# A change to a kernel

A Trainium2 kernel in Tile. Each change is traced through the code before it is run; then its result is given, and at the end why.

## The inputs

The reference program's inputs, by name, type and shape:

~~~text
x: float32 [2, 512, 1024]
ctx_4096: float32 [2, 1024, 1024]
g_xattn: float32 [1]
g_ffn: float32 [1]
L0_xattn_x1_scale: float32 [1]
L0_xattn_x1_zp: float32 [1]
L0_xattn_x2_scale: float32 [1]
L0_xattn_x2_zp: float32 [1]
L0_ffn_router_w: float32 [1024, 16]
L0_ffn_router_b: float32 [16]
L0_ffn_router_bias: float32 [16]
L0_ffn_ew1: float32 [16, 1024, 256]
L0_ffn_eb1: float32 [16, 256]
L0_ffn_ew2: float32 [16, 1024, 256]
L0_ffn_eb2: float32 [16, 256]
L0_ffn_ew3: float32 [16, 256, 1024]
L0_ffn_eb3: float32 [16, 1024]
L0_ffn_sw1: float32 [1024, 512]
L0_ffn_sb1: float32 [512]
L0_ffn_sw2: float32 [1024, 512]
L0_ffn_sb2: float32 [512]
L0_ffn_sw3: float32 [512, 1024]
L0_ffn_sb3: float32 [1024]
~~~

## The kernel

This version passes the check below.

~~~python
from contextlib import ExitStack
import concourse.bass as bass
import concourse.tile as tile
from concourse import mybir
from concourse.bass import ds, ts
from concourse.masks import make_identity
from concourse._compat import with_exitstack
F32 = mybir.dt.float32
F32R = mybir.dt.float32r
BF16 = mybir.dt.bfloat16
U8 = mybir.dt.uint8
I32 = mybir.dt.int32
AF = mybir.ActivationFunctionType
ALU = mybir.AluOpType
AX = mybir.AxisListType
P = 128
D = 1024
KD = D // P
B = 2
S = 512
TB = S // P
NT = B * TB
E = 16
QC = 32
NQ = P // QC
G = 4
INTER = 256
EC = INTER // P
SC = 2 * INTER // P
NC = SC + 2 * EC
KH = KD // 2
EPS = 1e-5
PAD = 128
NSLAB = 17
NW2K = 7
LOWEST = -3.4028234663852886e38
LOADS = "x.1 x.3 c.0 c.1 x.2 c.2 c.3 c.4 c.5 c.6 c.7.0 c.7.1 w.1.1 x.4 b w.1.0 w.0.1 x.5 w.0.0"
START = """
bn.0.0 bn.0.1 kb.12 ag.0 qa.0.dve kb.1 bn.1.0 bn.1.1 kb.3 ag.1 qp.0 qr.0.pool qa.1.pool stage.0 kb.2 q8.0.dve.0 bn.3.0
qp.1 bn.3.1 qc.0.act.0 c8.0.0.act.0 ag.3 ld qt.0.0 qr.1.pool qa.3.pool q8.1.dve kb.3 q8.0.dve.1 qp.3 qr.3.pool
qe.0.act.0 c8.0.0.dve.1 kb.3 cc.0.0.pool.0 q8.3.dve qc.1.act cc.0.0.pool.1 c8.0.1.act cc.0.1.act qt.1 qc.0.act.1
qe.1.dve mm.0.0 bn.2.0 qc.3.pool mm.1.0 bn.2.1 ag.2 qt.3 c8.0.3.act c8.0.2.pool qa.2.pool mm.1.1 qe.3.dve mm.0.1 qp.2
cc.0.2.dve c8.0.4.dve qr.2.pool qt.0.1 cc.0.3.act c8.0.5.act cc.0.4.pool mm.3.0 mm.3.1 mm.0.2 mm.1.2 qe.0.act.1 mm.3.2
c8.0.7.act.0 mm.0.3 q8.2.dve mm.1.3 qc.2.dve cc.0.5.pool mm.3.3 c8.0.6.dve mm.1.4 c8.0.7.pool.1 cc.0.6.dve mm.3.4
mm.0.4 cc.0.7.dve.0 qt.2 lw mm.1.5 mm.1.6 mm.1.7.0 cc.0.7.dve.1 qe.2.act e.1.0 mm.0.5 mm.1.7.1 wh.1.1.0.act e.1.1
mm.0.6 mm.0.7.0 mm.3.5 mm.0.7.1 e.0.0 mm.3.6 e.0.1 sq.1.0 sq.1.1 fm.1.pool fc.1.pool mm.2.0 bn.4.0 fa.1.dve bn.4.1
fm.0.pool sq.0.0 fr.1 fc.0.dve mm.2.1 pb fn.1.0 mm.2.2 mm.2.3 mm.2.4 sq.0.1 fa.0.pool bt wh.1.0.0.act wh.1.1.1.act
fr.0 mm.2.5 px.1.0.m xx.0 xh.1.0.act fn.1.1 xd.1 px.1.1.m xh.1.1.act fn.0.0 fn.0.1 xd.0 wl.1.0.0.pool ag.4 mm.3.7.0
px.0.0 px.0.1 xl.1.0 xl.1.1 xh.0.0.act mm.2.6 xh.0.1.act mm.3.7.1 mm.2.7.1 xl.0.0 mm.2.7.0 wh.1.0.1.act xl.0.1
qa.4.dve wl.1.1.1.pool wl.1.0.1.pool um.1.0.1.0 bn.5.0 qp.4 qr.4.pool bn.5.1 e.2.0 ag.5 wh.0.0.0.act wh.0.0.1.act
um.1.0.0.0 c8.1.1.pool qn.4.dve stage.1 wh.0.1.0.act e.3.0 wh.0.1.1.act c8.1.0.act qa.5.dve q8.4.act um.1.0.0.1
um.1.0.0.2 qp.5 wl.1.1.0.dve qr.5.dve um.1.0.1.1 wl.0.0.1.dve cc.1.0.act um.0.0.0.0 um.0.0.1.0 um.1.0.1.2
wl.0.0.0.pool um.0.0.1.1 lv us.1.0 q8.5.dve um.0.0.0.1 qc.4.act wl.0.1.0.dve c8.1.2.pool qt.4 qc.5.act wl.0.1.1.dve
qe.4.act um.0.0.0.2 qt.5 us.0.0 cc.1.1.pool ug.1.0 ud.1.0 um.0.0.1.2 e.2.1 cc.1.2.act c8.1.5.act c8.1.3.pool qe.5.dve
mm.4.0 mm.5.0 cc.1.3.pool cc.1.5.act c8.1.4.dve ug.0.0 ud.0.0 c8.1.6.dve bn.6.0 cc.1.4.pool mm.4.1 c8.1.7.pool
cc.1.6.act mm.4.2 sq.2.0 mm.5.1 wh.2.0.0.act cc.1.7.pool bn.6.1 mm.4.3 bn.7.0 bn.7.1 sq.2.1 mm.5.2 mm.4.4 ag.6 ag.7
qa.7.pool wh.2.0.1.dve e.3.1 qp.7 mm.5.3 wl.2.0.1.pool qr.7.dve mm.5.4 qa.6.dve mm.5.5 qn.7.dve q8.7.act mm.4.5
wh.2.1.0.dve qp.6 mm.5.6 qc.7.act mm.4.6 mm.4.7 mm.5.7 um.2.0.0.0 fm.2.pool qr.6.pool wh.2.1.1.dve fc.2.pool fm.3.pool
e.5.0 sq.3.0 fa.2.pool um.2.0.0.1 wl.2.0.0.dve um.2.0.1.0 e.4.0 um.2.0.1.1 qt.7 fc.3.pool sq.3.1 sq.5.0 qe.7.dve
um.2.0.0.2 q8.6.dve e.5.1 mm.7.0 fr.2 mm.7.1 wl.2.1.1.dve mm.7.2 wl.2.1.0.pool mm.7.3 mm.7.4 fa.3.pool mm.7.5 qc.6.act
mm.7.6 fr.3 qt.6 sq.5.1 mm.7.7 fm.5.pool um.2.0.1.2 fc.5.pool fa.5.pool fn.2.0 qe.6.act e.4.1 fn.2.1 xd.2 us.2.0 fr.5
px.2.0.m e.7.0 mm.6.0 fn.3.1 px.2.1 sq.4.0 e.7.1 xh.2.0.act fm.4.pool mm.6.1 mm.6.2 ug.2.0 ud.2.0 sq.7.0 mm.6.3 mm.6.4
mm.6.5 fn.3.0 xd.3 px.3.0.m px.3.1 mm.6.6 sq.4.1 fn.5.1 xh.2.1.act mm.6.7 fm.7.pool xl.2.0 xh.3.0.act xx.1 fn.5.0 xd.5
xh.3.1.act rc fc.4.dve xl.2.1 fa.4.pool sq.7.1 xl.3.0 e.6.0 px.5.1.m sq.6.0 um.2.256.1.0 xl.3.1 um.1.256.0.0 e.6.1
um.2.256.0.0 fm.6.dve fc.7.pool fa.7.pool fc.6.dve fr.7 sq.6.1 fa.6.pool px.5.0 um.1.256.0.1 fn.7.0 xh.5.1.act xc.5.1
fr.4 um.1.256.0.2 fn.7.1 xd.7 fr.6 fn.4.0 fn.6.1 xh.5.0.act xc.5.0 um.2.256.0.1 um.2.256.0.2 px.7.0.m fn.4.1 xd.4
px.7.1 xl.5.0 um.1.256.1.0 xh.7.1.dve xc.7.1 um.2.256.1.1 xl.7.1 px.4.0 fn.6.0 xd.6 px.6.1 us.2.256 um.2.256.1.2
px.4.1.m xl.5.1 us.1.256 um.0.256.0.0 xh.7.0.dve xc.7.0 ug.2.256 xh.6.1.act xc.6.1 xh.4.1.act xc.4.1 xl.4.1
um.0.256.1.0 um.1.256.1.1 xl.7.0 xh.4.0.dve xc.4.0 xl.4.0 xl.6.1 px.6.0.m um.1.256.1.2 um.0.256.0.1 ug.1.256
xh.6.0.act xc.6.0 xl.6.0 um.0.256.0.2 um.0.256.1.1 um.0.256.1.2 us.0.256 ug.0.256 lz pw ud.2.256 ud.1.256 ud.0.256
"""
@with_exitstack
def flamingo_block(
    ctx: ExitStack, tc: tile.TileContext,
    x, cx, scal, rw, rvec, hbias, ew1, ew2, ew3, eb3, sw1, sw2, sw3, sb3, out,
):
    nc = tc.nc
    xf = x.rearrange("b s d -> (b s) d")
    of = out.rearrange("b s d -> (b s) d")
    wide = ctx.enter_context(tc.tile_pool(name="wide", bufs=1))
    octs = ctx.enter_context(tc.tile_pool(name="octs", bufs=14))
    slabs = ctx.enter_context(tc.tile_pool(name="slabs", bufs=NSLAB))
    const = ctx.enter_context(tc.tile_pool(name="const", bufs=1))
    small = ctx.enter_context(tc.tile_pool(name="small", bufs=3))
    route = ctx.enter_context(tc.tile_pool(name="route", bufs=1))
    ps_mm = ctx.enter_context(tc.tile_pool(name="ps_mm", bufs=6, space=bass.MemoryType.PSUM))
    ps_tr = ctx.enter_context(tc.tile_pool(name="ps_tr", bufs=2, space=bass.MemoryType.PSUM))
    spill = ctx.enter_context(tc.tile_pool(name="spill", bufs=1, space=bass.MemoryType.DRAM))
    def slab(name, dtype, shape=(P, D)):
        return slabs.tile(list(shape), dtype, tag="slab", name=name)
    def octo(name, dtype, shape):
        return octs.tile(list(shape), dtype, tag="oct", name=name)
    zero = wide.tile([P, S], BF16, name="zero")
    ones = wide.tile([P, P], F32, name="ones")
    ident_b = wide.tile([P, P], BF16, name="ident_b")
    wide.tile([P, PAD], U8, name="pad")
    def bank(name, dtype=F32, shape=(P, 512)):
        return ps_mm.tile(list(shape), dtype, tag="mm", name=name)
    def tbank(name, dtype=F32, shape=(P, 512)):
        return ps_tr.tile(list(shape), dtype, tag="tr", name=name)
    sc_in = const.tile([P, 6], F32, name="sc_in")
    nc.sync.dma_start(sc_in, scal.partition_broadcast(P))
    X = [None] * NT
    x_after = [spill.tile([P, D], F32, name=f"x_after{t}") for t in range(NT)]
    h_all = [spill.tile([P, B * S], F32, name=f"h_all{c}") for c in range(NC)]
    dq = [nc.sync]
    def load_x(t, parts=1):
        X[t] = slab(f"X{t}", F32)
        for h in range(parts):
            cols = ts(h, D // parts)
            dq[0].dma_start(X[t][:, cols], xf[ts(t, P), cols])
    mhalf = const.tile([P, 1], F32, name="mhalf")
    nc.vector.memset(mhalf, -0.5)
    warm = const.tile([P, 1], F32, name="warm")
    nc.scalar.activation(warm, mhalf, AF.Silu)
    ident = const.tile([P, P], F32, name="ident")
    make_identity(nc, ident)
    nc.scalar.copy(ident_b, ident)
    rs = const.tile([P, 4], F32, name="rs")
    nc.vector.reciprocal(rs, sc_in[:, 0:4])
    rs1, rs2 = rs[:, 0:1], rs[:, 2:3]
    nz = const.tile([P, 4], F32, name="nz")
    nc.vector.tensor_scalar(nz, sc_in[:, 0:4], -1.0, None, ALU.mult)
    z8 = const.tile([P, 4], U8, name="z8")
    nc.vector.tensor_copy(z8, sc_in[:, 0:4])
    zodd = const.tile([P, 4], F32, name="zodd")
    nc.vector.tensor_tensor(zodd, z8, sc_in[:, 0:4], ALU.is_equal)
    z1c, z2c, nz1, nz2 = sc_in[:, 1:2], sc_in[:, 3:4], nz[:, 1:2], nz[:, 3:4]
    def pick(eng):
        return {"act": nc.scalar, "dve": nc.vector, "pool": nc.gpsimd}[eng]
    def copy(eng, out, src):
        if eng == "act":
            nc.scalar.copy(out, src)
        else:
            pick(eng).tensor_copy(out, src)
    def centre(eng, out, q8, nz):
        if eng == "act":
            nc.scalar.activation(out, q8, AF.Identity, bias=nz)
        else:
            pick(eng).tensor_scalar(out, q8, nz, 1.0, ALU.add, ALU.mult)
    H = D // 2
    half = lambda h: ts(h, H)
    cols = lambda h: slice(None) if h is None else half(h)
    tiles = lambda h: slice(None) if h is None else slice(h * KD // 2, (h + 1) * KD // 2)
    st_, mv_, ab_, q8_, qx_, pq_ = {}, {}, {}, {}, {}, {}
    xs, raw3 = [[], []], []
    def bn(t, h):
        if h == 0:
            st_[t] = small.tile([P, 2, 6], F32, name=f"st{t}", tag="st", bufs=4)
        nc.vector.bn_stats(st_[t][:, h, :], X[t][:, half(h)])
    def ag(t):
        mv_[t] = small.tile([P, 2], F32, name=f"mv{t}", tag="mv", bufs=4)
        nc.vector.bn_aggr(mv_[t], st_[t])
    def qa(t, eng):
        rb = [small.tile([P, 1], F32, name=f"{n}{t}", tag=n, bufs=4) for n in ("r", "qa", "qb")]
        ab_[t] = rb
        pick(eng).tensor_scalar(rb[0], mv_[t][:, 1:2], EPS, None, ALU.add)
    def qp(t):
        r = ab_[t][0]
        nc.gpsimd.tensor_tensor(r, r, mhalf, ALU.pow)
    def qr(t, eng):
        r, a, b = ab_[t]
        pick(eng).tensor_mul(a, r, rs1)
        pick(eng).tensor_scalar(b, mv_[t][:, 0:1], a, z1c, ALU.mult, ALU.subtract)
    def qn(t, eng):
        b = ab_[t][2]
        pick(eng).tensor_scalar(b, b, -1.0, None, ALU.mult)
    def q8(t, eng, h=None):
        if h in (0, None):
            q8_[t] = small.tile([P, D], U8, name=f"q8x{t}", tag="w2k", bufs=NW2K)
        a, b = ab_[t][1:]
        out, src = q8_[t][:, cols(h)], X[t][:, cols(h)]
        if eng == "act":
            nc.scalar.activation(out, src, AF.Identity, bias=b, scale=a)
        else:
            pick(eng).tensor_scalar(out, src, a, b, ALU.mult, ALU.subtract)
    def qc(t, eng, h=None):
        if h in (0, None):
            qx_[t] = small.tile([P, D], BF16, name=f"qx{t}", tag="w2k", bufs=NW2K)
        centre(eng, qx_[t][:, cols(h)], q8_[t][:, cols(h)], nz1)
    def qt(t, h=None):
        if h in (0, None):
            pq_[t] = tbank(f"pq{t}", BF16, (P, KD, P))
        for k in range(KD)[tiles(h)]:
            nc.tensor.transpose(pq_[t][:, k, :], qx_[t][:, ts(k, P)], ident_b)
    def qe(t, eng, h=None):
        copy(eng, qT[t // TB][:, t % TB, tiles(h)], pq_[t][:, tiles(h)])
    c8_, raws, qT, cq, acc = {}, {}, {}, {}, {}
    def c8(b, k, eng, h=None):
        if h in (0, None):
            c8_[b, k] = small.tile([P, D], U8, name=f"q8c{b}_{k}", tag="w2k", bufs=NW2K)
        out, src = c8_[b, k][:, cols(h)], raws[b, k][:, cols(h)]
        if eng == "act":
            nc.scalar.activation(out, src, AF.Identity, bias=z2c, scale=rs2)
        else:
            pick(eng).tensor_scalar(out, src, rs2, z2c, ALU.mult, ALU.add)
    def cc(b, k, eng, h=None):
        centre(eng, cq[b][k // KH][:, k % KH, cols(h)], c8_[b, k][:, cols(h)], nz2)
    def mm(t, k, h=None):
        b = t // TB
        if k == 0:
            acc[t] = [bank(f"at{t}_{h}") for h in range(2)]
        for h in range(2) if h is None else (h,):
            nc.tensor.matmul(
                acc[t][h], qT[b][:, t % TB, k, :], cq[b][k // KH][:, k % KH, half(h)], start=(k == 0), stop=(k == KD - 1)
            )
    sq_, md_, xn_, px_ = {}, {}, {}, {}
    def e(t, h):
        if h == 0:
            sq_[t] = [small.tile([P, 2], F32, name=f"{n}{t}", tag=n, bufs=4) for n in "sq"]
        xs = X[t][:, half(h)]
        nc.vector.scalar_tensor_tensor(
            xs, acc[t][h], cx_scale, xs, ALU.mult, ALU.add, accum_out=sq_[t][0][:, h : h + 1]
        )
    def sq(t, h):
        if h == 0:
            xn_[t] = slab(f"xn{t}", F32)
        s, q = sq_[t]
        nc.scalar.activation(
            xn_[t][:, half(h)], X[t][:, half(h)], AF.Square,
            bias=s[:, h : h + 1], scale=-float(H), accum_out=q[:, h : h + 1],
        )
    def fm(t, eng):
        s, eng = sq_[t][0], pick(eng)
        d = small.tile([P, 1], F32, name=f"d{t}", tag="d", bufs=4)
        eng.tensor_tensor(d, s[:, 0:1], s[:, 1:2], ALU.subtract)
        eng.tensor_scalar(d, d, d, H / 2.0, ALU.mult, ALU.mult)
        nm = small.tile([P, 1], F32, name=f"nm{t}", tag="nm", bufs=4)
        eng.tensor_scalar(nm, s[:, 0:1], s[:, 1:2], -1.0 / D, ALU.add, ALU.mult)
        md_[t] = nm, d
    def fc(t, eng):
        d = md_[t][1]
        pick(eng).tensor_scalar(d, sq_[t][1][:, 0:1], d, EPS * D * H * H, ALU.add, ALU.add)
    def fa(t, eng):
        d = md_[t][1]
        pick(eng).tensor_scalar(d, sq_[t][1][:, 1:2], d, 1.0 / (D * H * H), ALU.add, ALU.mult)
    def fr(t):
        d = md_[t][1]
        nc.gpsimd.tensor_tensor(d, d, mhalf, ALU.pow)
    def fn(t, h):
        nm, r = md_[t]
        nc.vector.tensor_scalar(xn_[t][:, half(h)], X[t][:, half(h)], nm, r, ALU.add, ALU.mult)
    def px(t, q, where="t"):
        px_[t, q] = (bank if where == "m" else tbank)(f"px{t}_{q}", F32, (P, 4, P))
        for k in range(4):
            nc.tensor.transpose(px_[t, q][:, k, :], xn_[t][:, ts(4 * q + k, P)], ident)
    def part(t):
        return slice(None), slice(None), ts(t % TB, P)
    def xh(t, q, eng):
        copy(eng, XH[t // TB][q][part(t)], px_[t, q])
    def xl(t, q):
        b, p = t // TB, part(t)
        nc.vector.tensor_tensor(XL[b][q][p], px_[t, q], XH[b][q][p].bitcast(F32), ALU.subtract)
    def xc(t, q):
        if not xs[1]:
            xs[1].extend(slab(f"xf1_{i}", F32, (P, 2, S)) for i in range(4))
        for i in range(2):
            nc.scalar.copy(xs[1][2 * q + i][:, :, ts(t % TB, P)], px_[t, q][:, ts(i, 2)])
    def xd(t):
        nc.sync.dma_start(x_after[t], X[t])
    def ud(c, lo):
        nc.sync.dma_start(h_all[c][:, lo : lo + 256], sa_[c, lo])
    def split(raw, hi, lo):
        nc.scalar.copy(hi, raw)
        nc.vector.tensor_tensor(lo, raw, hi.bitcast(F32), ALU.subtract)
        return hi, lo
    def split_in_one(name, raw):
        both = octo(name, F32R, (P, 2, *raw.shape[1:]))
        return split(raw, both[:, 0], both[:, 1])
    def load_up(name, w1, w2, c):
        raws = []
        for n, w in (("a", w1), ("b", w2)):
            raw = slab(f"{name}{n}{c}r", F32, (P, KD, P))
            dq[0].dma_start(raw, w(c))
            raws.append(raw)
        return raws
    def up_mm(name, c, b, w, lo=0, n=S, i=(0, 1)):
        cols = slice(lo, lo + n)
        got = []
        for i in i:
            p = bank(f"{name}p{c}_{b}_{lo}_{i}")[:, :n]
            wh, wl = w[i]
            for wx, xx, first, last in ((wh, XH, True, False), (wh, XL, False, False), (wl, XH, False, True)):
                for k in range(KD):
                    nc.tensor.matmul(
                        p, wx[:, k, :], xx[b][k // KH][:, k % KH, cols],
                        start=first and k == 0, stop=last and k == KD - 1,
                    )
            got.append(p)
        return got
    def temp(name, n=S):
        return small.tile([P, S], F32, name=name, tag="w2k", bufs=NW2K)[:, :n]
    def up_post(name, acc, b1, b2, n=S):
        sa = temp(name, n)
        nc.scalar.activation(sa, acc[0], AF.Silu, bias=b1)
        nc.vector.scalar_tensor_tensor(sa, acc[1], b2, sa, ALU.add, ALU.mult)
        return sa
    def prep_pair(name, wa, wb, W):
        lo, hi = slice(0, KH), slice(KH, KD)
        two = lambda n: tuple(slab(f"{name}{n}{m}", F32R, (P, KD, P)) for m in "hl")
        ah, al = two("a")
        W["B11"], W["B21"] = (ah[:, lo], al[:, lo]), (ah[:, hi], al[:, hi])
        t13, t24 = slab(f"{name}t13", F32, (P, KD, P)), slab(f"{name}t24", F32, (P, KD, P))
        sub = lambda out, p, q: nc.vector.tensor_tensor(out, p, q, ALU.subtract)
        sub(t13[:, lo], wb[:, lo], wa[:, lo])
        sub(t24[:, lo], wb[:, hi], t13[:, lo])
        sub(t13[:, hi], wb[:, hi], wb[:, lo])
        sub(t24[:, hi], wa[:, hi], t24[:, lo])
        split(wa, ah, al)
        yield
        b22 = slab(f"{name}b22", F32R, (P, KD, P))
        W["B22"] = split(wb[:, hi], b22[:, lo], b22[:, hi])
        yield
        for n, t in (("24", t24), ("13", t13)):
            h, l = split(t, *two(f"t{n}"))
            W[f"T{n[0]}"], W[f"T{n[1]}"] = (h[:, lo], l[:, lo]), (h[:, hi], l[:, hi])
            yield
    def pair(name, W, b1, b2, ci, gates=None, between=()):
        pa, pb, pc = (bank(f"{name}{n}") for n in "ABC")
        between = iter(between)
        def product(p, a, w, first):
            (xh, xl), (wh, wl) = A[a], W[w]
            for x, w, f, l in ((xh, wh, first, False), (xl, wh, False, False), (xh, wl, False, True)):
                for k in range(KH):
                    nc.tensor.matmul(
                        p, w[:, k, :], x[:, k, :], start=f and k == 0, stop=l and k == KH - 1,
                        skip_group_check=not first,
                    )
        def meanwhile():
            for step in next(between, ()):
                step()
        def gated(silu, b):
            if gates is not None:
                nc.gpsimd.tensor_tensor(silu, silu, gates[:, ts(b, S)], ALU.mult)
        def done(h, silu, b):
            nc.vector.tensor_tensor(h, h, silu, ALU.mult)
            nc.gpsimd.dma_start(h_all[ci][:, ts(b, S)], h)
        s1, s6, s7, s11 = (temp(f"{name}{n}") for n in ("s1", "s6", "s7", "s11"))
        product(pa, "A11", "B11", True)
        meanwhile()
        nc.scalar.copy(s1, pa)
        product(pb, "S2", "T2", True)
        meanwhile()
        nc.vector.scalar_tensor_tensor(s6, pb, b2, s1, ALU.add, ALU.add)
        product(pa, "A12", "B21", False)
        meanwhile()
        nc.scalar.activation(s11, pa, AF.Silu, bias=b1)
        gated(s11, 0)
        product(pb, "S3", "T3", False)
        meanwhile()
        nc.vector.scalar_tensor_tensor(s7, pb, b2, s1, ALU.add, ALU.add)
        product(pc, "S1", "T1", True)
        meanwhile()
        nc.vector.tensor_tensor(s7, pc, s7, ALU.add)
        product(pb, "A22", "T4", False)
        meanwhile()
        nc.vector.tensor_tensor(s1, pb, s1, ALU.add)
        nc.scalar.activation(s1, s1, AF.Silu, bias=b1)
        gated(s1, 1)
        done(s7, s1, 1)
        product(pc, "S4", "B22", False)
        meanwhile()
        nc.vector.tensor_tensor(s6, pc, s6, ALU.add)
        done(s6, s11, 0)
    def new_x(name):
        return [octo(f"{name}{q}", F32R, (P, KH, S)) for q in range(2)]
    XH, XL = [None] * B, [None] * B
    sw1c = lambda c: sw1[:, ts(c, P)].rearrange("(k p) n -> p k n", p=P)
    sw2c = lambda c: sw2[:, ts(c, P)].rearrange("(k p) n -> p k n", p=P)
    def load_w(c, i):
        wr.setdefault(c, {})[i] = slab(f"s{'ab'[i]}{c}r", F32, (P, KD, P))
        nc.sync.dma_start(wr[c][i], (sw1c, sw2c)[i](c))
    def load_c(b, k, h=None):
        if h in (0, None):
            if b == 0 or k < 6:
                if k % 2 == 0:
                    raws[b] = octo(f"cr{b}_{k}", F32, (P, 2, D))
                raws[b, k] = raws[b][:, k % 2]
            else:
                raws[b, k] = slab(f"cr{b}_{k}", F32)
        nc.sync.dma_start(raws[b, k][:, cols(h)], cx[b, ts(k, P), cols(h)])
    wsh = {}
    wr = {}
    NB = 2 * SC + 2 * E * EC
    br = const.tile([NB, P], F32, name="br")
    load_x(0, 2)
    for load in LOADS.split():
        kind, *at = load.split(".")
        at = [int(a) for a in at]
        if kind == "x":
            load_x(*at)
        elif kind == "c":
            load_c(0, *at)
        elif kind == "w":
            load_w(*at)
        else:
            nc.sync.dma_start(br, hbias)
    tg = const.tile([P, 2], F32, name="tg")
    nc.scalar.activation(tg, sc_in[:, 4:6], AF.Tanh)
    cx_scale = const.tile([P, 1], F32, name="cx_scale")
    nc.vector.tensor_mul(cx_scale, sc_in[:, 0:1], sc_in[:, 2:3])
    nc.vector.tensor_mul(cx_scale, cx_scale, tg[:, 0:1])
    tgf = tg[:, 1:2]
    bT = const.tile([P, NB], F32, name="bT")
    sb1c = lambda c: bT[:, c : c + 1]
    sb2c = lambda c: bT[:, SC + c : SC + c + 1]
    def sup_mm(c, b, lo=0, n=S, i=(0, 1)):
        return up_mm("s", c, b, wsh[c], lo, n, i)
    def sup_post(c, b, got, lo=0, n=S):
        h = up_post(f"sa{c}_{b}_{lo}", got, sb1c(c), sb2c(c), n)
        nc.sync.dma_start(h_all[c][:, b * S + lo : b * S + lo + n], h)
    nc.vector.memset(zero, 0.0)
    pz, pb_, up_, sa_ = [], [], {}, {}
    def kb(n):
        if not pz:
            pz.append(bank("pz"))
        for _ in range(n):
            nc.tensor.matmul(pz[0], zero[:, :P], zero, start=True, stop=True)
    def pb():
        pb_.append(tbank("pbt", F32, (P, NB)))
        nc.tensor.transpose(pb_[0], br, ident[:NB, :NB])
    def bt():
        nc.scalar.copy(bT, pb_[0])
    def wh(c, i, h, eng):
        if h == 0:
            both = octo(f"s{'ab'[i]}{c}", F32R, (P, 2, KD, P))
            wsh.setdefault(c, [None, None])[i] = both[:, 0], both[:, 1]
        copy(eng, wsh[c][i][0][:, ts(h, 4)], wr[c][i][:, ts(h, 4)])
    def wl(c, i, h, eng):
        (hi, lo), k = wsh[c][i], ts(h, 4)
        pick(eng).tensor_tensor(lo[:, k], wr[c][i][:, k], hi[:, k].bitcast(F32), ALU.subtract)
    def um(c, lo, i, p):
        if p == 0:
            up_[c, lo, i] = bank(f"sp{c}_{lo}_{i}")[:, :256]
        hi, lo_ = wsh[c][i]
        w, x = ((hi, XH), (hi, XL), (lo_, XH))[p]
        for k in range(KD):
            nc.tensor.matmul(
                up_[c, lo, i], w[:, k, :], x[0][k // KH][:, k % KH, lo : lo + 256],
                start=p == 0 and k == 0, stop=p == 2 and k == KD - 1,
            )
    def us(c, lo):
        sa_[c, lo] = temp(f"sa{c}_{lo}", 256)
        nc.scalar.activation(sa_[c, lo], up_[c, lo, 0], AF.Silu, bias=sb1c(c))
    def ug(c, lo):
        nc.vector.scalar_tensor_tensor(sa_[c, lo], up_[c, lo, 1], sb2c(c), sa_[c, lo], ALU.add, ALU.mult)
    def ld():
        for k in range(KD):
            load_c(1, k)
        load_x(6)
        load_x(7)
    def lw():
        nc.sync.dma_start(rwf[:, :, :E], rw.rearrange("(k p) e -> p k e", p=P))
        nc.sync.dma_start(rb4[:E], rvec[0:E].unsqueeze(1))
        nc.sync.dma_start(rbi, rvec[E : 2 * E].partition_broadcast(P))
    def lv():
        for i in range(2):
            load_w(2, i)
    rwf = const.tile([P, KD, QC], F32, name="rwf")
    rb4 = const.tile([P, 1], F32, name="rb4")
    rbi = const.tile([P, E], F32, name="rbi")
    tie_i = const.tile([P, E], I32, name="tie_i")
    tie = const.tile([P, E], F32, name="tie")
    lowest = const.tile([P, NT * E], F32, name="lowest")
    nc.gpsimd.memset(rb4, 0.0)
    nc.gpsimd.memset(rwf, 0.0)
    def rc():
        nc.gpsimd.memset(ones, 1.0)
        nc.gpsimd.iota(tie_i, pattern=[[-1, E]], base=E, channel_multiplier=0)
        nc.gpsimd.tensor_copy(tie, tie_i)
        nc.gpsimd.memset(lowest, LOWEST)
    def stage(b):
        qT[b] = octo(f"qT{b}", BF16, (P, TB, KD, P))
        cq[b] = [octo(f"cq{b}_{q}", BF16, (P, KH, D)) for q in range(2)]
    def lz():
        raw3.extend(load_up("s", sw1c, sw2c, 3))
    def pw():
        last = small.tile([P, 1], F32, name="last", tag="last", bufs=1)
        for t in (4, 6):
            nc.gpsimd.tensor_copy(last, xn_[t][:, D - 1 : D])
        xs[0].extend(router_x(0, nc.gpsimd))
    def xx(b):
        XH[b], XL[b] = new_x(f"XH{b}"), new_x(f"XL{b}")
    do = {f.__name__: f for f in (
        bn, ag, qa, qp, qr, qn, q8, qc, qt, qe, c8, cc, mm, e, sq, fm, fc, fa, fr, fn, px, xh, xl,
        kb, pb, bt, wh, wl, um, us, ug, ud, xd, xc, lz, pw, ld, lw, lv, rc, stage, xx,
    )}
    def rt(name, shape=(P, NT, E), dtype=F32):
        full = shape == (P, NT, E)
        return route.tile(list(shape), dtype, name=name, tag="full" if full else name, bufs=8 if full else 1)
    def over(v, n=E):
        return v.unsqueeze(2).to_broadcast([P, NT, n])
    def router_x(b, eng):
        xs = []
        for i in range(4):
            x = slab(f"xf{b}_{i}", F32, (P, 2, S))
            eng.tensor_tensor(
                x, XH[b][i // 2][:, ts(i % 2, 2)].bitcast(F32), XL[b][i // 2][:, ts(i % 2, 2)].bitcast(F32), ALU.add
            )
            xs.append(x)
        return xs
    def router_logits(b, lT, xs):
        pl = bank(f"pl{b}")
        for k in range(KD):
            q = k % NQ
            nc.tensor.matmul(
                pl[ts(q, QC)], rwf[:, k, :], xs[k // 2][:, k % 2], start=k < NQ, stop=k >= KD - NQ
            )
        lT.append(temp(f"lT{b}"))
        nc.scalar.activation(lT[b], pl, AF.Identity, bias=rb4)
    def router_turn(lT):
        logits = rt("logits")
        for b in range(B):
            plt = tbank(f"plt{b}", F32, (P, TB, NQ, QC))
            for t in range(TB):
                nc.tensor.transpose(plt[:, t], lT[b][:, ts(t, P)], ident)
            nc.vector.tensor_reduce(
                logits[:, ts(b, TB)], plt[:, :, :, :E].rearrange("p t q e -> p t e q"), AX.X, ALU.add
            )
        return logits
    def first_max(name, v, n):
        m = rt(f"{name}m", (P, NT))
        nc.vector.tensor_reduce(m, v, AX.X, ALU.max)
        o = rt(f"{name}o", (P, NT, n))
        nc.vector.tensor_tensor(o, v, over(m, n), ALU.is_equal)
        order = tie[:, E - n :].unsqueeze(1).to_broadcast([P, NT, n])
        nc.vector.tensor_mul(o, o, order)
        nc.vector.tensor_reduce(m, o, AX.X, ALU.max)
        nc.vector.tensor_tensor(o, order, over(m, n), ALU.is_equal)
        return o
    key = route.tile([P, E], F32, name="key")
    gate = route.tile([P, NT, E], F32, name="gate")
    n_chosen = route.tile([P, 1], I32, name="n_chosen")
    def choose(plt):
        mx = rt("mx", (P, NT))
        nc.vector.tensor_reduce(mx, plt, AX.X, ALU.max)
        ex = rt("ex")
        nc.vector.tensor_tensor(ex, plt, over(mx), ALU.subtract)
        nc.scalar.activation(ex, ex, AF.Exp)
        sm = rt("sm", (P, NT))
        nc.vector.tensor_reduce(sm, ex, AX.X, ALU.add)
        nc.vector.reciprocal(sm, sm)
        score = rt("score")
        nc.vector.tensor_mul(score, ex, over(sm))
        nc.vector.tensor_add(score, score, rbi.unsqueeze(1).to_broadcast([P, NT, E]))
        low = lowest.rearrange("p (t e) -> p t e", e=E)
        gm = rt("gm", (P, NT, G))
        nc.vector.tensor_reduce(gm, score.rearrange("p t (g e) -> p t g e", g=G), AX.X, ALU.max)
        go = first_max("g1", gm, G)
        nc.vector.copy_predicated(gm, go.bitcast(I32), low[:, :, :G])
        go2 = first_max("g2", gm, G)
        nc.vector.tensor_add(go, go, go2)
        kept = rt("kept")
        nc.vector.tensor_copy(
            kept.rearrange("p t (g e) -> p t g e", g=G), go.unsqueeze(3).to_broadcast([P, NT, G, E // G])
        )
        masked = rt("masked")
        nc.vector.tensor_copy(masked, low)
        nc.vector.copy_predicated(masked, kept.bitcast(I32), score)
        sel = first_max("e1", masked, E)
        nc.vector.copy_predicated(masked, sel.bitcast(I32), low)
        sel2 = first_max("e2", masked, E)
        nc.vector.tensor_add(sel, sel, sel2)
        nc.vector.tensor_mul(gate, score, sel)
        return sel
    def count(sel):
        pcn = tbank("pcn", F32, (P, NT, E))
        nc.tensor.matmul(pcn, ones, sel, start=True, stop=True)
        cnt = rt("cnt", (P, E))
        nc.vector.tensor_reduce(cnt, pcn.rearrange("p t e -> p e t"), AX.X, ALU.add)
        nc.vector.tensor_scalar(cnt, cnt, 0.0, None, ALU.is_gt)
        nc.vector.tensor_mul(key, cnt, tie)
        n = rt("n", (P, 1))
        nc.vector.tensor_reduce(n, cnt, AX.X, ALU.add)
        nc.vector.tensor_copy(n_chosen, n)
    def next_expert(j):
        m = rt(f"m{j}", (P, 1))
        nc.vector.tensor_reduce(m, key, AX.X, ALU.max)
        ei = rt(f"ei{j}", (P, 1), I32)
        nc.vector.tensor_scalar(ei, m, -1.0, float(E), ALU.mult, ALU.add)
        oh = rt(f"oh{j}", (P, E))
        nc.vector.tensor_scalar(oh, tie, m, None, ALU.is_equal)
        nc.vector.scalar_tensor_tensor(key, key, m, key, ALU.is_lt, ALU.mult)
        gj = rt(f"gj{j}")
        nc.vector.tensor_mul(gj, gate, oh.unsqueeze(1).to_broadcast([P, NT, E]))
        gv = rt(f"gv{j}", (P, NT))
        nc.vector.tensor_reduce(gv, gj, AX.X, ALU.add)
        bs = rt(f"bs{j}", (P, 2, EC, E))
        nc.vector.tensor_mul(
            bs, bT[:, 2 * SC :].rearrange("p (w e c) -> p w c e", w=2, c=EC),
            oh.unsqueeze(1).unsqueeze(1).to_broadcast([P, 2, EC, E]),
        )
        bv = rt(f"bv{j}", (P, 2, EC))
        nc.vector.tensor_reduce(bv, bs, AX.X, ALU.add)
        return dq[0].value_load(ei[0:1, 0:1], min_val=0, max_val=E - 1), gv, bv
    def expert_up(e):
        return [(lambda c, w=w: w[ds(e, 1), :, ts(c, P)].rearrange("o (k p) n -> p (o k) n", p=P)) for w in (ew1, ew2)]
    manual = ctx.enter_context(ExitStack())
    manual.enter_context(tc.manual_schedule())
    for step in START.split():
        name, *args = step.split(".")
        do[name](*(int(a) if a.isdigit() else a for a in args))
    W = {n: {} for n in range(NC)}
    prep = [None]
    def begin(n, raws):
        prep[0] = prep_pair(f"b{n}", *raws, W[n])
        next(prep[0])
    def go():
        next(prep[0], None)
    got = sup_mm(0, 1, 0, 256)
    begin(3, raw3)
    go()
    go()
    sup_post(0, 1, got, 0, 256)
    go()
    lT = []
    for b in range(B):
        router_logits(b, lT, xs[b])
    plt = router_turn(lT)
    got = sup_mm(0, 1, 256, 256)
    sel = choose(plt)
    sup_post(0, 1, got, 256, 256)
    got1 = sup_mm(1, 1, i=(0,))
    count(sel)
    got1 += sup_mm(1, 1, i=(1,))
    chosen = [next_expert(j) for j in range(2)]
    a11, a12, a21, a22 = xs[0][:2], xs[0][2:], xs[1][:2], xs[1][2:]
    s1, s2, s3, s4 = a22, a11, a21, a12
    A = {"A11": (XH[0][0], XL[0][0]), "A12": (XH[0][1], XL[0][1]), "A22": (XH[1][1], XL[1][1])}
    def sum_x(out, p, q, op):
        for i in range(2):
            nc.vector.tensor_tensor(out[i], p[i], q[i], op)
    def split_x(name, src):
        hi, lo = A[name] = [octo(f"{name}{n}", F32R, (P, KH, S)) for n in "hl"]
        for i in range(2):
            split(src[i], hi[:, ts(i, 2)], lo[:, ts(i, 2)])
    sum_x(s1, a22, a21, ALU.add)
    sum_x(s3, a11, a21, ALU.subtract)
    sum_x(s2, s1, a11, ALU.subtract)
    split_x("S2", s2)
    sup_post(1, 1, got1)
    split_x("S3", s3)
    sum_x(s4, a12, s2, ALU.subtract)
    got2 = sup_mm(2, 1)
    sup_post(2, 1, got2)
    g_row = [spill.tile([B * S], F32, name=f"g_row{j}") for j in range(2)]
    gates = [None] * 2
    raws_up = {}
    def load_block(n):
        j, c = divmod(n - SC, EC)
        raws_up[n] = load_up(f"e{j}", *expert_up(chosen[j][0]), c)
    def load_gates(j):
        gates[j] = slab(f"gates{j}", F32)
        nc.sync.dma_start(gates[j], g_row[j].partition_broadcast(P))
    load_block(SC)
    for j in range(2):
        nc.sync.dma_start(g_row[j].rearrange("(t p) -> p t", p=P), chosen[j][1])
    f = lambda fn, *a: (lambda: fn(*a))
    pair("s3", W[3], sb1c(3), sb2c(3), 3, None, (
        [f(split_x, "S1", s1)],
        [f(split_x, "S4", s4)],
        [f(lambda: begin(SC, raws_up[SC]))],
        [go],
        [go],
        [go, f(load_block, SC + 1), f(load_gates, 0)],
    ))
    down_prep = []
    for n in range(SC, NC):
        j, c = divmod(n - SC, EC)
        bv = chosen[j][2]
        if n + 1 < NC:
            between = (
                [f(begin, n + 1, raws_up[n + 1])], [], [go], [go], [go], [],
                [f(load_block, n + 2)] if n + 2 < NC else [],
            )
        else:
            between = down_prep
        if c == 0 and j == 1:
            load_gates(1)
        if n == NC - 1:
            break
        pair(f"b{n}", W[n], bv[:, 0, c : c + 1], bv[:, 1, c : c + 1], n, gates[j], between)
    def expert_row(w, e, c=None):
        if c is None:
            return w[ds(e, 1), :].rearrange("o d -> (o d)").partition_broadcast(P)
        return w[ds(e, 1), ts(c, P), :].rearrange("o p d -> (o p) d")
    def w3_rows(c):
        if c < SC:
            return sw3[ts(c, P), :]
        j, c = divmod(c - SC, EC)
        return expert_row(ew3, chosen[j][0], c)
    hid, w3, raw_down = [], [], {}
    def load_down(c):
        raw_down[c] = slab(f"h{c}r", F32), slab(f"d{c}r", F32)
        for raw, src in zip(raw_down[c], (h_all[c], w3_rows(c))):
            nc.sync.dma_start(raw, src)
    def split_down(c):
        for n, raw, got in zip("hd", raw_down[c], (hid, w3)):
            if c == 0:
                got.append(split(raw, *(slab(f"{n}{c}{m}", F32R) for m in "hl")))
            else:
                got.append(split_in_one(f"{n}{c}", raw))
    def down_mm(po, t, c, cols):
        (hh, hl), (wh, wl) = hid[c], w3[c]
        for p, cl in zip(po, cols):
            nc.tensor.matmul(p, hh[:, ts(t, P)], wh[:, cl], start=c == 0, stop=False)
            nc.tensor.matmul(p, hh[:, ts(t, P)], wl[:, cl], start=False, stop=False)
        for p, cl in zip(po, cols):
            nc.tensor.matmul(p, hl[:, ts(t, P)], wh[:, cl], start=False, stop=c == NC - 1)
    def bias_row(name, row):
        bb = slab(name, F32)
        dq[0].dma_start(bb, row)
        return bb
    n, bv = NC - 1, chosen[1][2]
    load_down(0)
    pair(f"b{n}", W[n], bv[:, 0, 1:2], bv[:, 1, 1:2], n, gates[1], (
        [f(load_down, 1)],
        [f(split_down, 0), f(load_down, 2)],
        [f(split_down, 1)],
        [f(split_down, 2), f(load_down, 3)],
        [f(split_down, 3), f(load_down, 4)],
        [f(split_down, 4), f(load_down, 5)],
        [f(load_down, 6)],
    ))
    gt = rt("gt", (P, 2, NT))
    for j in range(2):
        nc.vector.tensor_scalar(gt[:, j], chosen[j][1], tgf, None, ALU.mult)
    rows = []
    def load_rows():
        rows.append((bias_row("sb", sb3.partition_broadcast(P)), lambda t: tgf))
        for j in range(2):
            rows.append((bias_row(f"eb{j}", expert_row(eb3, chosen[j][0])), lambda t, j=j: gt[:, j, t : t + 1]))
    def down_load(t):
        X[t] = slab(f"Y{t}", F32)
        nc.sync.dma_start(X[t], x_after[t])
    def down_bias(t):
        for bb, scale in rows:
            nc.vector.scalar_tensor_tensor(X[t], bb, scale(t), X[t], ALU.mult, ALU.add)
    def down_end(po, t, cols):
        for p, cl in zip(po, cols):
            nc.vector.scalar_tensor_tensor(X[t][:, cl], p, tgf, X[t][:, cl], ALU.mult, ALU.add)
            nc.sync.dma_start(of[ts(t, P), cl], X[t][:, cl])
    halves = [half(0), half(1)]
    first, rest, last = (4, 5, 6), (7, 0, 1, 2), 3
    po = {t: [bank(f"po{t}_{h}") for h in range(2)] for t in first}
    for c in range(NC):
        if c == 0:
            split_down(5)
        if c == 1:
            load_down(7)
            split_down(6)
        if c == 2:
            split_down(7)
            load_rows()
            for t in first:
                down_load(t)
        if c == 4:
            for t in first:
                down_bias(t)
        for t in first:
            down_mm(po[t], t, c, halves)
    for t in first:
        down_end(po[t], t, halves)
    order = (*rest, last)
    for t in order[:2]:
        down_load(t)
    for n, t in enumerate(rest):
        down_bias(t)
        po = [bank(f"po{t}_{h}") for h in range(2)]
        for c in range(NC):
            down_mm(po, t, c, halves)
        down_end(po, t, halves)
        if n + 2 < len(order):
            down_load(order[n + 2])
    down_bias(last)
    for cl in (slice(0, 512), slice(512, 768), slice(768, 1024)):
        po = [bank(f"po{last}_{cl.start}")[:, : cl.stop - cl.start]]
        for c in range(NC):
            down_mm(po, last, c, [cl])
        down_end(po, last, [cl])
    manual.close()
    def attention_exact(b):
        cqs = []
        for k in range(KD):
            if k % 2 == 0:
                two = octo(f"cg{b}_{k}", F32, (P, 2, D))
            c = two[:, k % 2]
            dq[0].dma_start(c, cx[b, ts(k, P), :])
            c8_[b, k] = small.tile([P, D], U8, name=f"q8g{b}_{k}", tag="w2k", bufs=NW2K)
            nc.vector.tensor_scalar(c8_[b, k], c, rs2, z2c, ALU.mult, ALU.add)
            nc.vector.tensor_scalar(c, c8_[b, k], z2c, None, ALU.subtract)
            cqs.append(c)
        xx(b)
        for t in range(b * TB, b * TB + TB):
            load_x(t)
            for h in range(2):
                bn(t, h)
            ag(t)
            qa(t, "pool")
            qp(t)
            qr(t, "pool")
            q8(t, "dve")
            q = slab(f"qy{t}", F32)
            nc.vector.tensor_scalar(q, q8_[t], z1c, None, ALU.subtract)
            qyT = slab(f"qyT{t}", F32, (P, KD, P))
            for h in range(2):
                pt = tbank(f"pqy{t}_{h}", F32, (P, 4, P))
                for k in range(4):
                    nc.tensor.transpose(pt[:, k, :], q[:, ts(4 * h + k, P)], ident)
                nc.scalar.copy(qyT[:, ts(h, 4), :], pt)
            acc[t] = [bank(f"ay{t}_{h}") for h in range(2)]
            for k in range(KD):
                for h in range(2):
                    nc.tensor.matmul(
                        acc[t][h], qyT[:, k, :], cqs[k][:, half(h)], start=(k == 0), stop=(k == KD - 1)
                    )
            for h in range(2):
                e(t, h)
                sq(t, h)
            fm(t, "pool")
            fc(t, "pool")
            fa(t, "pool")
            fr(t)
            for h in range(2):
                fn(t, h)
                px(t, h)
                xh(t, h, "act")
                xl(t, h)
    def mlp(name, n, up, down, b1, b2, row, scale):
        bb = bias_row(f"{name}bias", row)
        for t in range(NT):
            nc.vector.scalar_tensor_tensor(X[t], bb, scale(t), X[t], ALU.mult, ALU.add)
        for c in range(n):
            w = [split_in_one(f"{name}w{i}_{c}", raw) for i, raw in enumerate(load_up(name, *up, c))]
            h = slab(f"{name}h{c}", F32)
            for b in range(B):
                sa = up_post(f"{name}sa{c}_{b}", up_mm(name, c, b, w), b1(c), b2(c))
                nc.vector.tensor_copy(h[:, ts(b, S)], sa)
            hh, hl = split_in_one(f"{name}hs{c}", h)
            raw = slab(f"{name}d{c}", F32)
            dq[0].dma_start(raw, down(c))
            wh, wl = split_in_one(f"{name}ds{c}", raw)
            for t in range(NT):
                for i in range(2):
                    p = bank(f"{name}q{c}_{t}_{i}")
                    for x, y, first, last in ((hh, wh, True, False), (hh, wl, False, False), (hl, wh, False, True)):
                        nc.tensor.matmul(p, x[:, ts(t, P)], y[:, half(i)], start=first, stop=last)
                    xs = X[t][:, half(i)]
                    nc.vector.scalar_tensor_tensor(xs, p, scale(t), xs, ALU.mult, ALU.add)
    bad = rt("bad", (P, 1), I32)
    badf = rt("badf", (P, 2))
    nc.vector.tensor_tensor(badf[:, 0:1], zodd[:, 1:2], zodd[:, 3:4], ALU.mult)
    nc.vector.tensor_scalar(badf[:, 1:2], n_chosen, 2.0, None, ALU.is_le)
    nc.vector.tensor_tensor(badf[:, 0:1], badf[:, 0:1], badf[:, 1:2], ALU.mult)
    nc.vector.tensor_copy(bad, badf[:, 0:1])
    fits = nc.values_load(bad[0:1, 0:1], min_val=0, max_val=1)
    dq[0] = nc.gpsimd
    with tc.If(fits < 1):
        for b in range(B):
            attention_exact(b)
        lT = []
        for b in range(B):
            router_logits(b, lT, router_x(b, nc.vector))
        count(choose(router_turn(lT)))
        mlp(
            "s", SC, (sw1c, sw2c), lambda c: sw3[ts(c, P), :], sb1c, sb2c,
            sb3.partition_broadcast(P), lambda t: tgf,
        )
        n_exp = nc.values_load(n_chosen[0:1, 0:1], min_val=2, max_val=E)
        with tc.For_i(0, n_exp):
            e_, gv, bv = next_expert(2)
            nc.vector.tensor_scalar(gv, gv, tgf, None, ALU.mult)
            mlp(
                "e", EC, expert_up(e_), lambda c: expert_row(ew3, e_, c),
                lambda c: bv[:, 0, c : c + 1], lambda c: bv[:, 1, c : c + 1],
                expert_row(eb3, e_), lambda t: gv[:, t : t + 1],
            )
        for t in range(NT):
            for h in range(2):
                dq[0].dma_start(of[ts(t, P), half(h)], X[t][:, half(h)])
_OUTS = [((2, 512, 1024), "float32")]
def _pack(i):
    import numpy as _np
    cat = lambda *names: _np.concatenate([_np.asarray(i[n]).reshape(-1) for n in names])
    return [
        i["x"],
        i["ctx_4096"],
        cat("L0_xattn_x1_scale", "L0_xattn_x1_zp", "L0_xattn_x2_scale", "L0_xattn_x2_zp", "g_xattn", "g_ffn"),
        i["L0_ffn_router_w"],
        cat("L0_ffn_router_b", "L0_ffn_router_bias"),
        cat("L0_ffn_sb1", "L0_ffn_sb2", "L0_ffn_eb1", "L0_ffn_eb2").reshape(-1, P),
        i["L0_ffn_ew1"],
        i["L0_ffn_ew2"],
        i["L0_ffn_ew3"],
        i["L0_ffn_eb3"],
        i["L0_ffn_sw1"],
        i["L0_ffn_sw2"],
        i["L0_ffn_sw3"],
        i["L0_ffn_sb3"],
    ]
def kernel(**inputs):
    import numpy as _np
    import concourse.bacc as _bacc
    import concourse.tile as _tile
    from concourse import mybir as _mybir
    from concourse.bass_utils import run_bass_kernel_spmd as _run
    nc = _bacc.Bacc("TRN2", target_bir_lowering=False, num_devices=1)
    arrays, args = {}, []
    for n, a in enumerate(_pack(inputs)):
        a = _np.ascontiguousarray(a)
        arrays[f"in_{n}_dram"] = a
        args.append(nc.dram_tensor(f"in_{n}_dram", a.shape, _mybir.dt.from_np(a.dtype), kind="ExternalInput").ap())
    for i, (shape, dtype) in enumerate(_OUTS):
        dt = _mybir.dt.from_np(_np.dtype(dtype))
        args.append(nc.dram_tensor(f"out_{i}_dram", shape, dt, kind="ExternalOutput").ap())
    with _tile.TileContext(nc) as tc:
        flamingo_block(tc, *args)
    r = _run(nc, [arrays], core_ids=[0])
    got = tuple(r.results[0][f"out_{i}_dram"] for i in range(len(_OUTS)))
    return got[0]
~~~

## The check

Each version is built for the chip and then run in the instruction-level simulator with its race detector on. The run must end, and the outputs must be finite and agree with the reference within bounds. A version can fail by a data race, a semaphore race, a deadlock, NaN or inf, wrong values, a read of memory that it has not written, or a refusal by the build. The simulator fills memory that was never written with NaN and refuses most reads of bytes that still belong to an earlier tile. Tile gives a tile its slot at its first write; tiles of one tag take their slots in the order in which the code first writes them, while other ready work may be reordered; a deadlock over slots is found when the kernel is built.

## Change 1, to the kernel above

~~~diff
--- before.py
+++ after.py
@@ -9,6 +9,7 @@
 F32R = mybir.dt.float32r
 BF16 = mybir.dt.bfloat16
 U8 = mybir.dt.uint8
+U16 = mybir.dt.uint16
 I32 = mybir.dt.int32
 AF = mybir.ActivationFunctionType
 ALU = mybir.AluOpType
@@ -34,13 +35,13 @@
 NSLAB = 17
 NW2K = 7
 LOWEST = -3.4028234663852886e38
-LOADS = "x.1 x.3 c.0 c.1 x.2 c.2 c.3 c.4 c.5 c.6 c.7.0 c.7.1 w.1.1 x.4 b w.1.0 w.0.1 x.5 w.0.0"
+LOADS = "x.0.2 s x.1 x.3 c.0 c.1 x.2 c.2 c.3 c.4 c.5 c.6 c.7.0 c.7.1 w.1.1 x.4 b w.1.0 w.0.1 x.5 w.0.0"
 START = """
 bn.0.0 bn.0.1 kb.12 ag.0 qa.0.dve kb.1 bn.1.0 bn.1.1 kb.3 ag.1 qp.0 qr.0.pool qa.1.pool stage.0 kb.2 q8.0.dve.0 bn.3.0
-qp.1 bn.3.1 qc.0.act.0 c8.0.0.act.0 ag.3 ld qt.0.0 qr.1.pool qa.3.pool q8.1.dve kb.3 q8.0.dve.1 qp.3 qr.3.pool
-qe.0.act.0 c8.0.0.dve.1 kb.3 cc.0.0.pool.0 q8.3.dve qc.1.act cc.0.0.pool.1 c8.0.1.act cc.0.1.act qt.1 qc.0.act.1
+qp.1 bn.3.1 qc.0.dve.0 c8.0.0.act.0 ag.3 ld qt.0.0 qr.1.pool qa.3.pool q8.1.dve kb.3 q8.0.dve.1 qp.3 qr.3.pool
+qe.0.act.0 c8.0.0.dve.1 kb.3 cc.0.0.pool.0 q8.3.dve qc.1.dve cc.0.0.pool.1 c8.0.1.act cc.0.1.dve qt.1 qc.0.dve.1
 qe.1.dve mm.0.0 bn.2.0 qc.3.pool mm.1.0 bn.2.1 ag.2 qt.3 c8.0.3.act c8.0.2.pool qa.2.pool mm.1.1 qe.3.dve mm.0.1 qp.2
-cc.0.2.dve c8.0.4.dve qr.2.pool qt.0.1 cc.0.3.act c8.0.5.act cc.0.4.pool mm.3.0 mm.3.1 mm.0.2 mm.1.2 qe.0.act.1 mm.3.2
+cc.0.2.dve c8.0.4.dve qr.2.pool qt.0.1 cc.0.3.dve c8.0.5.act cc.0.4.pool mm.3.0 mm.3.1 mm.0.2 mm.1.2 qe.0.act.1 mm.3.2
 c8.0.7.act.0 mm.0.3 q8.2.dve mm.1.3 qc.2.dve cc.0.5.pool mm.3.3 c8.0.6.dve mm.1.4 c8.0.7.pool.1 cc.0.6.dve mm.3.4
 mm.0.4 cc.0.7.dve.0 qt.2 lw mm.1.5 mm.1.6 mm.1.7.0 cc.0.7.dve.1 qe.2.act e.1.0 mm.0.5 mm.1.7.1 wh.1.1.0.act e.1.1
 mm.0.6 mm.0.7.0 mm.3.5 mm.0.7.1 e.0.0 mm.3.6 e.0.1 sq.1.0 sq.1.1 fm.1.pool fc.1.pool mm.2.0 bn.4.0 fa.1.dve bn.4.1
@@ -49,15 +50,15 @@
 px.0.0 px.0.1 xl.1.0 xl.1.1 xh.0.0.act mm.2.6 xh.0.1.act mm.3.7.1 mm.2.7.1 xl.0.0 mm.2.7.0 wh.1.0.1.act xl.0.1
 qa.4.dve wl.1.1.1.pool wl.1.0.1.pool um.1.0.1.0 bn.5.0 qp.4 qr.4.pool bn.5.1 e.2.0 ag.5 wh.0.0.0.act wh.0.0.1.act
 um.1.0.0.0 c8.1.1.pool qn.4.dve stage.1 wh.0.1.0.act e.3.0 wh.0.1.1.act c8.1.0.act qa.5.dve q8.4.act um.1.0.0.1
-um.1.0.0.2 qp.5 wl.1.1.0.dve qr.5.dve um.1.0.1.1 wl.0.0.1.dve cc.1.0.act um.0.0.0.0 um.0.0.1.0 um.1.0.1.2
-wl.0.0.0.pool um.0.0.1.1 lv us.1.0 q8.5.dve um.0.0.0.1 qc.4.act wl.0.1.0.dve c8.1.2.pool qt.4 qc.5.act wl.0.1.1.dve
-qe.4.act um.0.0.0.2 qt.5 us.0.0 cc.1.1.pool ug.1.0 ud.1.0 um.0.0.1.2 e.2.1 cc.1.2.act c8.1.5.act c8.1.3.pool qe.5.dve
-mm.4.0 mm.5.0 cc.1.3.pool cc.1.5.act c8.1.4.dve ug.0.0 ud.0.0 c8.1.6.dve bn.6.0 cc.1.4.pool mm.4.1 c8.1.7.pool
-cc.1.6.act mm.4.2 sq.2.0 mm.5.1 wh.2.0.0.act cc.1.7.pool bn.6.1 mm.4.3 bn.7.0 bn.7.1 sq.2.1 mm.5.2 mm.4.4 ag.6 ag.7
+um.1.0.0.2 qp.5 wl.1.1.0.dve qr.5.dve um.1.0.1.1 wl.0.0.1.dve cc.1.0.dve um.0.0.0.0 um.0.0.1.0 um.1.0.1.2
+wl.0.0.0.pool um.0.0.1.1 lv us.1.0 q8.5.dve um.0.0.0.1 qc.4.dve wl.0.1.0.dve c8.1.2.pool qt.4 qc.5.dve wl.0.1.1.dve
+qe.4.act um.0.0.0.2 qt.5 us.0.0 cc.1.1.pool ug.1.0 ud.1.0 um.0.0.1.2 e.2.1 cc.1.2.dve c8.1.5.act c8.1.3.pool qe.5.dve
+mm.4.0 mm.5.0 cc.1.3.pool cc.1.5.dve c8.1.4.dve ug.0.0 ud.0.0 c8.1.6.dve bn.6.0 cc.1.4.pool mm.4.1 c8.1.7.pool
+cc.1.6.dve mm.4.2 sq.2.0 mm.5.1 wh.2.0.0.act cc.1.7.pool bn.6.1 mm.4.3 bn.7.0 bn.7.1 sq.2.1 mm.5.2 mm.4.4 ag.6 ag.7
 qa.7.pool wh.2.0.1.dve e.3.1 qp.7 mm.5.3 wl.2.0.1.pool qr.7.dve mm.5.4 qa.6.dve mm.5.5 qn.7.dve q8.7.act mm.4.5
-wh.2.1.0.dve qp.6 mm.5.6 qc.7.act mm.4.6 mm.4.7 mm.5.7 um.2.0.0.0 fm.2.pool qr.6.pool wh.2.1.1.dve fc.2.pool fm.3.pool
+wh.2.1.0.dve qp.6 mm.5.6 qc.7.dve mm.4.6 mm.4.7 mm.5.7 um.2.0.0.0 fm.2.pool qr.6.pool wh.2.1.1.dve fc.2.pool fm.3.pool
 e.5.0 sq.3.0 fa.2.pool um.2.0.0.1 wl.2.0.0.dve um.2.0.1.0 e.4.0 um.2.0.1.1 qt.7 fc.3.pool sq.3.1 sq.5.0 qe.7.dve
-um.2.0.0.2 q8.6.dve e.5.1 mm.7.0 fr.2 mm.7.1 wl.2.1.1.dve mm.7.2 wl.2.1.0.pool mm.7.3 mm.7.4 fa.3.pool mm.7.5 qc.6.act
+um.2.0.0.2 q8.6.dve e.5.1 mm.7.0 fr.2 mm.7.1 wl.2.1.1.dve mm.7.2 wl.2.1.0.pool mm.7.3 mm.7.4 fa.3.pool mm.7.5 qc.6.dve
 mm.7.6 fr.3 qt.6 sq.5.1 mm.7.7 fm.5.pool um.2.0.1.2 fc.5.pool fa.5.pool fn.2.0 qe.6.act e.4.1 fn.2.1 xd.2 us.2.0 fr.5
 px.2.0.m e.7.0 mm.6.0 fn.3.1 px.2.1 sq.4.0 e.7.1 xh.2.0.act fm.4.pool mm.6.1 mm.6.2 ug.2.0 ud.2.0 sq.7.0 mm.6.3 mm.6.4
 mm.6.5 fn.3.0 xd.3 px.3.0.m px.3.1 mm.6.6 sq.4.1 fn.5.1 xh.2.1.act mm.6.7 fm.7.pool xl.2.0 xh.3.0.act xx.1 fn.5.0 xd.5
@@ -99,7 +100,6 @@
     def tbank(name, dtype=F32, shape=(P, 512)):
         return ps_tr.tile(list(shape), dtype, tag="tr", name=name)
     sc_in = const.tile([P, 6], F32, name="sc_in")
-    nc.sync.dma_start(sc_in, scal.partition_broadcast(P))
     X = [None] * NT
     x_after = [spill.tile([P, D], F32, name=f"x_after{t}") for t in range(NT)]
     h_all = [spill.tile([P, B * S], F32, name=f"h_all{c}") for c in range(NC)]
@@ -133,11 +133,8 @@
             nc.scalar.copy(out, src)
         else:
             pick(eng).tensor_copy(out, src)
-    def centre(eng, out, q8, nz):
-        if eng == "act":
-            nc.scalar.activation(out, q8, AF.Identity, bias=nz)
-        else:
-            pick(eng).tensor_scalar(out, q8, nz, 1.0, ALU.add, ALU.mult)
+    def centre(eng, out, q, nz):
+        pick(eng).tensor_scalar(out, q, 255.0, nz, ALU.min, ALU.add)
     H = D // 2
     half = lambda h: ts(h, H)
     cols = lambda h: slice(None) if h is None else half(h)
@@ -167,7 +164,7 @@
         pick(eng).tensor_scalar(b, b, -1.0, None, ALU.mult)
     def q8(t, eng, h=None):
         if h in (0, None):
-            q8_[t] = small.tile([P, D], U8, name=f"q8x{t}", tag="w2k", bufs=NW2K)
+            q8_[t] = small.tile([P, D], U16, name=f"q8x{t}", tag="w2k", bufs=NW2K)
         a, b = ab_[t][1:]
         out, src = q8_[t][:, cols(h)], X[t][:, cols(h)]
         if eng == "act":
@@ -188,7 +185,7 @@
     c8_, raws, qT, cq, acc = {}, {}, {}, {}, {}
     def c8(b, k, eng, h=None):
         if h in (0, None):
-            c8_[b, k] = small.tile([P, D], U8, name=f"q8c{b}_{k}", tag="w2k", bufs=NW2K)
+            c8_[b, k] = small.tile([P, D], U16, name=f"q8c{b}_{k}", tag="w2k", bufs=NW2K)
         out, src = c8_[b, k][:, cols(h)], raws[b, k][:, cols(h)]
         if eng == "act":
             nc.scalar.activation(out, src, AF.Identity, bias=z2c, scale=rs2)
@@ -383,7 +380,6 @@
     wr = {}
     NB = 2 * SC + 2 * E * EC
     br = const.tile([NB, P], F32, name="br")
-    load_x(0, 2)
     for load in LOADS.split():
         kind, *at = load.split(".")
         at = [int(a) for a in at]
@@ -393,6 +389,8 @@
             load_c(0, *at)
         elif kind == "w":
             load_w(*at)
+        elif kind == "s":
+            nc.sync.dma_start(sc_in, scal.partition_broadcast(P))
         else:
             nc.sync.dma_start(br, hbias)
     tg = const.tile([P, 2], F32, name="tg")
@@ -801,7 +799,7 @@
             qr(t, "pool")
             q8(t, "dve")
             q = slab(f"qy{t}", F32)
-            nc.vector.tensor_scalar(q, q8_[t], z1c, None, ALU.subtract)
+            nc.vector.tensor_scalar(q, q8_[t], 255.0, z1c, ALU.min, ALU.subtract)
             qyT = slab(f"qyT{t}", F32, (P, KD, P))
             for h in range(2):
                 pt = tbank(f"pqy{t}_{h}", F32, (P, 4, P))
~~~

### Trace

1. The diff, in order.
   - A `U16` dtype name is added.
   - `LOADS` gains `x.0.2 s` at its front.
   - In `START`, several `qc.*.act` and `cc.*.act` steps become `dve`.
   - `nc.sync.dma_start(sc_in, scal.partition_broadcast(P))` is removed right after the `sc_in` tile call. It touches `sc_in`, [128, 6] F32, pool `const`.
   - `centre` loses its scalar-engine branch and becomes `(q min 255.0) + nz`.
   - `q8` and `c8` tiles become U16, [128, 1024], tag `w2k`.
   - `load_x(0, 2)` before the loop is removed.
   - The loop gains `elif kind == "s"`, which issues the `sc_in` DMA.
   - `attention_exact` uses `255.0, z1c, ALU.min, ALU.subtract`.

2. `U16` and the `w2k` slots. A U16 tile of 1024 columns takes 2048 bytes per partition. `qx` is BF16 [P, D], 2048 bytes, and `temp` is F32 [P, 512], 2048 bytes. The tag's slot is the maximum of its tiles, already 2048, with `bufs=NW2K` = 7. SBUF does not grow. The order of first writes in `w2k` follows the step order in `START`, where only engine suffixes changed, so that order stays.

3. `LOADS` parsing. First token `x.0.2`: kind `x`, `at = [0, 2]`, so `load_x(0, 2)`, the same two half loads as the removed line. Second token `s`: kind `s`, `at = []`, which goes to the new branch. Third token `x.1`: `load_x(1)`. A middle token, `c.7.0`, gives `load_c(0, 7, 0)`. `b` still falls to the `else` branch. Last token `w.0.0` gives `load_w(0, 0)`. The slab order X0, X1, X3 is that of the earlier code, so the slab rotation is the same.

4. `centre` without the scalar branch. Does any step still pass `act` to it, so that `nc.scalar.tensor_scalar` would be called? The `qc` steps after the change are `qc.0.dve.0`, `qc.0.dve.1`, `qc.1.dve`, `qc.2.dve`, `qc.3.pool`, `qc.4.dve`, `qc.5.dve`, `qc.6.dve`, `qc.7.dve`. The `cc` steps carry `pool` or `dve`: 0.1 and 0.3 are `dve`, 1.0, 1.2, 1.5 and 1.6 are `dve`, and 1.1, 1.3, 1.4 and 1.7 are `pool`. None carries `act`.

5. Operands and values of the new `centre`. Inputs are U16 in SBUF, the output is BF16 in SBUF, the first scalar is an fp32 immediate and the second is the [P, 1] F32 column `nz1` or `nz2`. The Trainium skill's Vector page allows a constant or a [P, 1] operand as a scalar; no PSUM operand is involved, so the Pool form is not barred on that ground. A quantized value of 300 was clipped to 255 by the U8 store; it is now held as 300 and clipped by `min 255.0`, and then the zero point is taken off. A negative value needs the unsigned store to clip at 0, as it did for U8; the Trainium skill does not state this conversion. For 0 to 255 the arithmetic is unchanged: exact in fp32.

6. `z8` remains U8 and `zodd` still compares it with `sc_in`. Its meaning is unaltered, provided `sc_in` holds data when it is read.

7. The moved DMA. Who writes `sc_in` before its first read? The old writer stood directly under `sc_in = const.tile([P, 6], F32, name="sc_in")`. Following the code downward after the change: `X`, `x_after`, `h_all`, the definition of `load_x`, `mhalf` and its memset, `warm`, `make_identity`, `nc.scalar.copy(ident_b, ident)`. Next comes `nc.vector.reciprocal(rs, sc_in[:, 0:4])`. None of these lines writes `sc_in`.

8. Further readers in the same place: `nc.vector.tensor_scalar(nz, sc_in[:, 0:4], -1.0, None, ALU.mult)`, `nc.vector.tensor_copy(z8, sc_in[:, 0:4])` and `nc.vector.tensor_tensor(zodd, z8, sc_in[:, 0:4], ALU.is_equal)`. All four run as plain Python statements at the top of `flamingo_block`. The `for load in LOADS.split()` loop stands far below, after `br = const.tile([NB, P], F32, name="br")`. No hunk moves the `rs`, `nz`, `z8` or `zodd` lines.

9. Could the scheduler lift the DMA ahead of the readers? Dependencies come from the order of accesses as the code makes them. Four reads are recorded first; the DMA is a later write of the same bytes, so it is a write after read and must wait for the reads. Reordering of ready work cannot turn it into their producer. Moreover, `sc_in` would get its slot at its first write, which comes after these reads, so the reads refer to a tile with no slot and no data.

10. Is the reading harmless because the values are unused? `rs1` scales `qr`, `rs2` scales `c8`, and `nz1` and `nz2` feed `centre`. They feed the whole attention, and `rs` is never recomputed. If the read were let through, memory holding NaN would give NaN in `rs` and `nz`. The `Tanh` on `sc_in[:, 4:6]` and the `cx_scale` product, both after the loop, do come after the DMA and are sound.

11. `attention_exact`: `q8_[t]` is now U16 and `min 255.0` then `subtract z1c` repeats step 5's arithmetic on the Vector engine. Its second centring, `nc.vector.tensor_scalar(c, c8_[b, k], z2c, None, ALU.subtract)`, keeps no clip; there `c8_[b, k]` is allocated as U8 by its own line, so the store clips it.

12. Weighing. The dtype change, the clip and the engine moves hold together. The moved `sc_in` load leaves `reciprocal`, `nz`, `z8` and `zodd` reading a tile that nothing has written, on every schedule. This is met before anything else, either as the tile's access is recorded or when the first Vector read runs. The likely report is a read of unwritten memory; NaN downstream or a refusal over a slotless tile are nearby forms of the same fault. The forecast is a failure by reading memory never written.

Verdict before the run: it reads memory that it has not written, or goes out of bounds (chance of passing: 4 in 100).

### Result

The version read memory that it had not written, or went out of bounds.

~~~text
RuntimeError: Attempt to read data for sbuf tensor sc_in_85 (id: 9) accessed memory that's uninitialized
~~~

## Trying a fix

Steps 7 to 9 found it: `sc_in_85` is the tile `sc_in`, read by `reciprocal`, `nz`, `z8` and `zodd` before the `s` token's DMA. Moving these readers below the `LOADS` loop supplies the order and keeps `x.0.2 s`; moving the DMA back would undo it.

~~~diff
--- before.py
+++ after.py
@@ -117,14 +117,4 @@
     make_identity(nc, ident)
     nc.scalar.copy(ident_b, ident)
-    rs = const.tile([P, 4], F32, name="rs")
-    nc.vector.reciprocal(rs, sc_in[:, 0:4])
-    rs1, rs2 = rs[:, 0:1], rs[:, 2:3]
-    nz = const.tile([P, 4], F32, name="nz")
-    nc.vector.tensor_scalar(nz, sc_in[:, 0:4], -1.0, None, ALU.mult)
-    z8 = const.tile([P, 4], U8, name="z8")
-    nc.vector.tensor_copy(z8, sc_in[:, 0:4])
-    zodd = const.tile([P, 4], F32, name="zodd")
-    nc.vector.tensor_tensor(zodd, z8, sc_in[:, 0:4], ALU.is_equal)
-    z1c, z2c, nz1, nz2 = sc_in[:, 1:2], sc_in[:, 3:4], nz[:, 1:2], nz[:, 3:4]
     def pick(eng):
         return {"act": nc.scalar, "dve": nc.vector, "pool": nc.gpsimd}[eng]
@@ -394,4 +384,14 @@
         else:
             nc.sync.dma_start(br, hbias)
+    rs = const.tile([P, 4], F32, name="rs")
+    nc.vector.reciprocal(rs, sc_in[:, 0:4])
+    rs1, rs2 = rs[:, 0:1], rs[:, 2:3]
+    nz = const.tile([P, 4], F32, name="nz")
+    nc.vector.tensor_scalar(nz, sc_in[:, 0:4], -1.0, None, ALU.mult)
+    z8 = const.tile([P, 4], U8, name="z8")
+    nc.vector.tensor_copy(z8, sc_in[:, 0:4])
+    zodd = const.tile([P, 4], F32, name="zodd")
+    nc.vector.tensor_tensor(zodd, z8, sc_in[:, 0:4], ALU.is_equal)
+    z1c, z2c, nz1, nz2 = sc_in[:, 1:2], sc_in[:, 3:4], nz[:, 1:2], nz[:, 3:4]
     tg = const.tile([P, 2], F32, name="tg")
     nc.scalar.activation(tg, sc_in[:, 4:6], AF.Tanh)
~~~

Every reader of `sc_in` now follows its DMA. The helpers look up `rs1`, `z1c` and `nz1` only when called, and the first call comes with `START`, below the new place. No tile is added, and the slab and `w2k` orders stay. What remains is a fault hidden so far in the U16 stores or the `min` form of `centre`, such as a negative value that is not clipped at 0; that looks unlikely. Chance of passing: 88 in 100.

The patched version passed the check.

The run confirms that, with the four readers after the loop, the U16 stores, the `min` clip and the engine moves pass on the test's inputs; the patched version was not run on a chip. It does not show that the clip at 0 or at 255.0 was exercised. The patch cures the fault and adds no extra order beyond the data's own. It gives up no part of the change.

## Why change 1 failed

The rule that decides is the check's own: memory that nothing has written may not be read by a Vector instruction such as `reciprocal`. Tile takes dependencies from the order of accesses in the code, so a DMA written after its readers cannot become their producer. Before the change, the DMA directly under the `sc_in` tile call protected these lines.

By the code, a chip would be harmed too: `rs` and `nz` would come from whatever bytes lay there. This was not run on a chip.

The trace in hindsight. The forecast was right, and for the right cause. Steps 7 and 8 decided it, by listing the lines between the tile call and `reciprocal` and finding no writer of `sc_in`; step 10 rightly shows that the values matter.

The result settles the doubt left in step 12 between a refusal over a slotless tile and a refused read: it was a refused read of uninitialized data. Step 5 left the clip at 0 of the unsigned store open. The patched version keeps those U16 stores and passes, so they are accepted on the test's inputs; whether a negative value occurred there is not shown, and nothing is shown about the chip. Step 9's remark that the tile had no slot at those reads is an inference that the message does not confirm.

To carry over. When a change moves a load into a later loop, list every reader of that tile in code order and check that each one that needs the loaded data stands after the new place, above all the setup lines that run directly and not inside functions called later.
